# A change to a kernel

A Trainium2 kernel in raw Bass. Each change is traced through the code before it is run; then its result is given, and at the end why.

## The kernel

This version passes the check below. Parts that the changes do not touch are left out, as marked.

~~~python
from contextlib import ExitStack
import concourse.bass as bass
from concourse import mybir
STAGE = 3
F32 = mybir.dt.float32
F32R = mybir.dt.float32r
BF16 = mybir.dt.bfloat16
I32 = mybir.dt.int32
ALU = mybir.AluOpType
ACT = mybir.ActivationFunctionType
X = mybir.AxisListType.X
ds = bass.ds
P = 128
MAGIC = 12582912.0
MASKED = -1.0e30
LN_EPS = 1e-05
def build(nc, A):
    B, N, C = A["x"].shape
    H, DH = 16, C // 16
    TB = N // P
    NT = B * TB
    KC = C // P
# ... lines 23 to 28 left out
    WCH = 4
# ... lines 30 to 33 left out
    I = N // HK
    E, _, F = A["wg"].shape
    J = 2 * P
    JT = J // P
    RJOBS = (2 * NT * P + E * (J - 1)) // J
# ... lines 39 to 41 left out
    out_tok = A["out"].rearrange("b (t p) c -> p (b t) c", p=P)
    wqkv_v = A["w_qkv"].rearrange("(t p) c -> p t c", p=P)
    xg = nc.dram_tensor("xg", (RJOBS, J, C), F32, kind="Internal").ap()
    yg = nc.dram_tensor("yg", (RJOBS, J, C), F32, kind="Internal").ap()
    xg_rows = xg.rearrange("r j c -> (r j) c")
    yg_rows = yg.rearrange("r j c -> (r j) c")
    wproj_v = A["w_proj"].rearrange("(t p) c -> p t c", p=P)
    with ExitStack() as ctx:
        where = [(nc.sbuf_base + 31) // 32 * 32]
        def sb(name, shape, dt=F32):
            size = 4 if dt in (F32, F32R, I32) else 2
            for n in shape[1:]:
                size *= n
            size = (size + 31) // 32 * 32
            where[0] += size
            assert where[0] <= nc.sbuf_usable_end, (name, where[0])
            return nc.alloc_sbuf_tensor_at(name, shape, dt, offset=where[0] - size)
        def sem(name):
            return ctx.enter_context(nc.semaphore(name))
        xs = sb("xs", [P, NT, C])
        ident = sb("ident", [P, P])
# ... lines 63 to 67 left out
        mhalf = sb("mhalf", [P, NT])
        psum = ctx.enter_context(nc.psum_tensor("psum", [P, 8, 512], F32))
# ... lines 70 to 106 left out
        stats = sb("stats", [P, TB, 6])
# ... lines 108 to 118 left out
        after_a = where[0]
        wraw = sb("wraw", [P, WALL, C])
        wtern = sb("wtern", [P, WALL, C], BF16)
        where[0] = after_a
# ... lines 123 to 166 left out
        s_out = sem("s_out")
# ... lines 168 to 176 left out
        def _(sp):
# ... lines 178 to 199 left out
        def _(pool):
# ... lines 201 to 231 left out
            def low_parts(b):
                for k in range(OG // 2):
                    pool.wait_ge(hi_ready, OG // 2 * b + k + 1)
                    part = slice(2 * k, 2 * k + 2)
# ... lines 236 to 241 left out
        def _(act):
# ... lines 243 to 293 left out
        def _(dve):
# ... lines 295 to 315 left out
            for i in range(WALL // WCH):
                part = slice(i * WCH, (i + 1) * WCH)
# ... lines 318 to 336 left out
                step(b, "scale", nc.vector.tensor_scalar(qs[:], qs_r[:], 127.0, None, ALU.mult))
# ... lines 338 to 356 left out
            def residual(b):
                for t in range(TB):
                    dve.wait_ge(proj_ps, TB * b + t + 1)
                    row = xs[:, ds(TB * b + t, 1), :].rearrange("p a c -> p (a c)")
# ... lines 361 to 365 left out
                ins.then_inc(own_sem["stats"], 1)
                dve.wait_ge(own_sem["stats"], b + 1)
            def variance(b):
# ... lines 369 to 371 left out
                nc.vector.tensor_scalar(ve[:], mv[:, :, 1], LN_EPS, None, ALU.add).then_inc(var_ready, 1)
            def normalise(b):
# ... lines 374 to 378 left out
                for t in range(TB):
                    row = xs[:, ds(TB * b + t, 1), :].rearrange("p a c -> p (a c)")
                    ins = nc.vector.tensor_scalar(row, resid[:, t, :], mv[:, t, 0:1], rstd[:, t:t + 1], ALU.subtract, ALU.mult)
                ins.then_inc(x1_done, 1)
            def attention_rows(b):
# ... lines 384 to 404 left out
                nc.vector.tensor_scalar(aq[:], attn[:], MAGIC, 127.0, ALU.subtract, ALU.min).then_inc(aq_ready, 1)
# ... lines 406 to 427 left out
        def _(pe):
            mm = nc.tensor.matmul
            pe.wait_ge(s_wsum, 1)
            mm(psum[:, 0, 0:2], ones[:], wtot[:], start=True, stop=True).then_inc(s_wtot_ps, 1)
# ... lines 432 to 559 left out
        where[0] = mark_b
# ... lines 561 to 578 left out
        where[0] = max(end_b, end_a)
# ... lines 580 to 602 left out
        with nc.Block() as block:
            @block.sync
            def _(sp):
# ... lines 606 to 615 left out
                if STAGE == 2:
                    sp.wait_ge(x2_done, 1)
                    sp.dma_start(out_tok, xs[:]).then_inc(s_out, 16)
                    sp.wait_ge(s_out, 16)
            @block.gpsimd
            def _(pool):
# ... lines 622 to 630 left out
                def low_part(h, e, first):
                    pool.wait_ge(kvh_ready, h + 1)
                    if not first:
                        pool.wait_ge(y_ps, h - 1)
                    nc.gpsimd.tensor_tensor(kvl[e][:].rearrange("p k n -> p (k n)"), kv[e][:].rearrange("p a n -> p (a n)"),
                                            kvh[e][:].rearrange("p k n -> p (k n)").bitcast(F32), ALU.subtract).then_inc(kvl_ready, 1)
# ... lines 637 to 649 left out
            def _(act):
                for u in range(NT):
                    b, hc = u // 2, u % 2
                    act.wait_ge(cT_ps, u + 1)
                    nc.scalar.activation(cT[:, :, b, hc * P:(hc + 1) * P], psum[:, (2 * u) % 8, :].rearrange("p (k n) -> p k n", n=P),
                                         ACT.Copy).then_inc(cT_done, 1)
                act.wait_ge(cT_done, NT)
                def squares(h, e, first):
# ... lines 658 to 660 left out
                    nc.scalar.activation(kv[e][:, :, 0:I], a[:, :, ds(I * h, I)], ACT.Square).then_inc(kv_sq, 1)
                def high_part(h, e, first):
                    act.wait_ge(kv_sq, h + 1)
                    act.wait_ge(kv_ready, h + 1)
                    if not first:
                        act.wait_ge(y_ps, h - 1)
                    nc.scalar.activation(kvh[e][:].rearrange("p k n -> p (k n)"), kv[e][:].rearrange("p a n -> p (a n)"),
                                         ACT.Copy).then_inc(kvh_ready, 1)
# ... lines 669 to 679 left out
                nc.scalar.activation(g2[:], lnv2[:], ACT.Exp, scale=-0.5).then_inc(g2_ready, 1)
            @block.vector
            def _(dve):
# ... lines 683 to 692 left out
                def scale_by_q(h, e, first):
# ... lines 694 to 698 left out
                    for s in range(I):
                        ys = y[:, :, :, off[s]:off[s] + I - s]
                        last = (I - s - 1) * (I + 1) + 1
# ... lines 702 to 717 left out
                for u in range(NT):
                    dve.wait_ge(yT_ps, u + 1)
                    nc.vector.tensor_tensor(xs[:, u, :], xs[:, u, :], conv_out_bank(u), ALU.add).then_inc(res2, 1)
# ... lines 721 to 724 left out
                nc.vector.bn_stats(stats2[:, NT - 1, :], xs[:, NT - 1, :]).then_inc(own2, 1)
# ... lines 726 to 730 left out
                nc.vector.tensor_scalar(ve2[:], mv2[:, :, 1], LN_EPS, None, ALU.add).then_inc(own2, 1)
# ... lines 732 to 736 left out
                nc.vector.tensor_scalar(n1[:], n2[:], -0.5, 1.5, ALU.mult, ALU.add).then_inc(own2, 1)
# ... lines 738 to 744 left out
            def _(pe):
                mm = nc.tensor.matmul
# ... lines 747 to 786 left out
        UNITS = E + A["sg"].shape[1] // F
        assert UNITS == E + 2
        FT = [(f, min(P, F - f)) for f in range(0, F, P)]
# ... lines 790 to 811 stand in the diff
        keys = sb("keys", [P, NT, E])
        rest = sb("rest", [P, NT, E])
        one1 = sb("one1", [P, NT, E])
        one2 = sb("one2", [P, NT, E])
        both = sb("both", [P, NT, E])
        slots = sb("slots", [P, NT, E])
        before_t = sb("before_t", [P, NT, E])
        count = sb("count", [P, E])
        jobs_e = sb("jobs_e", [P, E])
        end_e = sb("end_e", [P, E])
# ... lines 822 to 849 stand in the diff
        rt_ready = sem("rt_ready")
        lg_ps = sem("lg_ps")
# ... lines 852 to 858 left out
        s_stg = [sem("s_stg_g"), sem("s_stg_u"), sem("s_stg_d")]
        s_row = [sem("s_row0"), sem("s_row1")]
# ... lines 861 to 868 stand in the diff
        hh_ready = sem("hh_ready")
        hl_ready = sem("hl_ready")
        dn_ps = sem("dn_ps")
# ... lines 872 to 907 stand in the diff
                return [(slice(0, P), slice(0, F // P)), (slice(0, F % P), slice(F // P, NF))]
# ... lines 909 to 971 stand in the diff
                pool.wait_ge(slot_ready, 1)
                for t in range(NT):
                    for w in range(2):
# ... lines 975 to 1033 stand in the diff
                def link(ins):
                    chain3[0] += 1
                    ins.then_inc(own3, 1)
                    dve.wait_ge(own3, chain3[0])
# ... lines 1038 to 1059 stand in the diff
                    link(tr(tot, ex[:], X, ALU.add))
                    link(nc.vector.reciprocal(rtot, tot))
                    link(tt(gates[:], ex[:], over(rtot), ALU.mult))
# ... lines 1063 to 1074 left out
                    tt(both[:], one1[:], one2[:], ALU.add).then_inc(both_ready, 1)
                    link(tt(tot, top, top2, ALU.add))
                    link(tsc(tot, tot, 1e-20, None, ALU.add))
# ... lines 1078 to 1083 stand in the diff
                    dve.wait_ge(pre_ps, 1)
                    for t in range(1, NT):
                        link(tt(before_t[:, t, :], before_t[:, t - 1, :], total[:, t - 1, :], ALU.add))
# ... lines 1087 to 1100 left out
                    link(tt(slots[:], slots[:], per_expert(base_e[:]), ALU.add))
                    link(tt(keys[:], slots[:], one1[:], ALU.mult))
                    link(tr(slot_f[:, 0, :], keys[:], X, ALU.add))
# ... lines 1104 to 1114 stand in the diff
                        part = slice(t * P, (t + 1) * P)
                        ins = nc.vector.tensor_tensor(xl[e][:, :, part], psum[:, TR + t, :].rearrange("p (k n) -> p k n", n=P),
                                                      xh[e][:, :, part].bitcast(F32), ALU.subtract)
# ... lines 1118 to 1187 stand in the diff
                pe.wait_ge(s_r, 16)
                for k in range(KC):
# ... lines 1190 to 1212 stand in the diff
                    mm(psum[:, LG, 2 * NT * E:3 * NT * E], ones[:], both[:].rearrange("p t e -> p (t e)"), start=True, stop=True)\
                        .then_inc(pre_ps, 1)
                def turn_rows(m, e):
                    pe.wait_ge(s_row[e], 8 * m + 16 - 8 * e)
                    for t in range(JT):
# ... lines 1218 to 1264 stand in the diff
def kernel(**inputs):
    import numpy as _np
    import concourse.bacc as _bacc
# ... lines 1268 to 1279 left out
~~~

## The check

Each version is built for the chip and then run in the instruction-level simulator with its race detector on. The run must end, and the outputs must be finite and agree with the reference within bounds. A version can fail by a data race, a semaphore race, a deadlock, NaN or inf, wrong values, a read of memory that it has not written, or a refusal by the build. The simulator fills memory that was never written with NaN and refuses most reads of bytes that still belong to an earlier tile.

## Change 1, to the kernel above

~~~diff
--- before.py
+++ after.py
@@ -790,22 +790,29 @@
         NF = len(FT)
         where[0] = mark_b
         stg = [sb("stg_g", [P, KC, F]), sb("stg_u", [P, KC, F]), sb("stg_d", [P, NF, C])]
-        wh = [[sb(f"wh_g{i}", [P, KC, F], F32R), sb(f"wh_u{i}", [P, KC, F], F32R), sb(f"wh_d{i}", [P, NF, C], F32R)] for i in range(2)]
-        wl = [[sb(f"wl_g{i}", [P, KC, F], F32R), sb(f"wl_u{i}", [P, KC, F], F32R), sb(f"wl_d{i}", [P, NF, C], F32R)] for i in range(2)]
+        over_sets, wh, wl = where[0], [], []
+        for i in range(2):
+            wh.append([sb(f"wh_g{i}", [P, KC, F], F32R), sb(f"wh_u{i}", [P, KC, F], F32R), sb(f"wh_d{i}", [P, NF, C], F32R)])
+            wl.append([sb(f"wl_g{i}", [P, KC, F], F32R), sb(f"wl_u{i}", [P, KC, F], F32R), sb(f"wl_d{i}", [P, NF, C], F32R)])
+            if i == 0:
+                end_set = where[0]
+        end_sets, where[0] = where[0], over_sets
+        got = [sb(f"got{i}", [P, JT, 2, C]) for i in range(2)]
+        fin = [sb(f"fin{i}", [P, JT, C]) for i in range(2)]
+        assert where[0] <= end_set
+        where[0] = end_sets
         sil = sb("sil", [P, NF, J])
         hr = sb("hr", [P, NF, J])
-        hh = sb("hh", [P, NF, J], F32R)
-        hl = sb("hl", [P, NF, J], F32R)
+        hh = [sb(f"hh{i}", [P, NF, J], F32R) for i in range(2)]
+        hl = [sb(f"hl{i}", [P, NF, J], F32R) for i in range(2)]
         xrow = [sb(f"xrow{i}", [P, JT, C]) for i in range(2)]
         xh = [sb(f"xh{i}", [P, KC, J], F32R) for i in range(2)]
         xl = [sb(f"xl{i}", [P, KC, J], F32R) for i in range(2)]
         yout = sb("yout", [P, JT, C])
         acc = sb("acc", [P, NT, C])
-        fin = sb("fin", [P, JT, C])
         rin = sb("rin", [E, C])
         rth = sb("rth", [P, KC, E], F32R)
         rtl = sb("rtl", [P, KC, E], F32R)
-        at_got = where[0]
         lg = sb("lg", [P, NT, E])
         ex = sb("ex", [P, NT, E])
         gates = sb("gates", [P, NT, E])
@@ -822,28 +829,26 @@
         base_e = sb("base_e", [P, E])
         le = sb("le", [P, RJOBS, E])
         exp_of = sb("exp_of", [P, RJOBS])
-        routing_end, where[0] = where[0], at_got
-        got = sb("got", [P, JT, 2, C])
-        where[0] = max(where[0], routing_end)
         exp_i = sb("exp_i", [P, RJOBS], I32)
         slot_f = sb("slot_f", [P, 2, NT])
         slot_i = sb("slot_i", [P, 2, NT], I32)
         gate = sb("gate", [P, 2, NT])
         t16 = [sb(f"t16_{i}", [P, NT]) for i in range(6)]
-        mv3 = sb("mv3", [P, JT, 2])
         stats3 = sb("stats3", [P, JT, 6])
-        ve3 = sb("ve3", [P, JT])
+        mv3 = [sb(f"mv3{i}", [P, JT, 2]) for i in range(2)]
+        ve3 = [sb(f"ve3{i}", [P, JT]) for i in range(2)]
         g3 = sb("g3", [P, JT])
         m1 = sb("m1", [P, JT])
         m2 = sb("m2", [P, JT])
-        rstd3 = sb("rstd3", [P, JT])
+        rstd3 = [sb(f"rstd3{i}", [P, JT]) for i in range(2)]
+        shift3 = [sb(f"shift3{i}", [P, JT]) for i in range(2)]
         NA = NT // JT
-        FIRST_B = NA + RJOBS
-        NJ = FIRST_B + NA
+        NE = 6
+        FIRST_R = NA + NE
+        FIRST_B = FIRST_R + RJOBS
+        NJ = FIRST_B + NA - NE
+        LAST_SET = RJOBS + 2
         TR, LG, DN = 5, 7, 3
-        c0_ps = sem("c0_ps")
-        c0_hi = sem("c0_hi")
-        c0_lo = sem("c0_lo")
         s_r = sem("s_r")
         rt_ps = sem("rt_ps")
         rth_ready = sem("rth_ready")
@@ -861,8 +866,10 @@
         xt_ps = sem("xt_ps")
         xh_ready = sem("xh_ready")
         xl_ready = sem("xl_ready")
-        whi_ready = sem("whi_ready")
-        wlo_ready = sem("wlo_ready")
+        whi_gu = sem("whi_gu")
+        wlo_gu = sem("wlo_gu")
+        whi_d = sem("whi_d")
+        wlo_d = sem("wlo_d")
         gu_ps = sem("gu_ps")
         sil_ready = sem("sil_ready")
         hr_ready = sem("hr_ready")
@@ -872,36 +879,54 @@
         down_out = sem("down_out")
         y_copied = sem("y_copied")
         s_y = sem("s_y")
-        s_got = sem("s_got")
+        s_got = [sem("s_got0"), sem("s_got1")]
         got_used = sem("got_used")
-        ownf = {n: sem("ownf_" + n) for n in ("a", "b", "stats", "m1", "m2", "m3", "m4")}
+        own_f = {n: sem("own_f_" + n) for n in ("sum", "stats", "aggr", "m1", "m2", "m3", "m4")}
         ve3_ready = sem("ve3_ready")
         g3_ready = sem("g3_ready")
+        shift_ready = sem("shift_ready")
         fin_ready = sem("fin_ready")
         with nc.Block() as block:
-            def passes(eng, job, between=None):
-                job(0, 0, 0, "a", 0, False)
-                if between is not None:
-                    between()
-                job(1, 1, 0, "a", 1, False)
+            class Job:
+                def __init__(self, kind, c, m, e, wset, wp, own_d=False, next_gu=False):
+                    self.kind, self.c, self.m, self.e, self.wset, self.wp = kind, c, m, e, wset, wp
+                    self.own_d, self.next_gu = own_d, next_gu
+            def job_a(c, e):
+                return Job("a", c, c, e, 0, 0, next_gu=isinstance(c, int) and c == NA - 1)
+            def job_s(c, e):
+                fixed = isinstance(c, int)
+                return Job("s", c, c + NA, (NA + e) % 2, 1, 1, own_d=fixed and c == 0, next_gu=fixed and c == NE - 1)
+            def job_r(c, e):
+                return Job("r", c, c + FIRST_R, (FIRST_R + e) % 2, c + 2, e, own_d=True, next_gu=True)
+            def job_b(c):
+                return Job("b", c, FIRST_B + c - NE, (FIRST_B + c - NE) % 2, LAST_SET, LAST_SET % 2, own_d=(c == NE))
+            def passes(eng, job, after_a=None, after_s=None, before_last=None):
+                job(job_a(0, 0), None)
+                job(job_a(1, 1), job_a(0, 0))
                 with eng.Fori(1, NA // 2 - 1) as i:
                     for e in range(2):
-                        job(2 * i + e, e, 0, "a", 2 * i + e, False)
-                job(NA - 2, 0, 0, "a", NA - 2, False)
-                job(NA - 1, 1, 0, "a", NA - 1, True)
-                job(NA, 0, 1, "r", 0, True)
+                        job(job_a(2 * i + e, e), job_a(2 * i + e - 1, 1 - e))
+                job(job_a(NA - 2, 0), job_a(NA - 3, 1))
+                job(job_a(NA - 1, 1), job_a(NA - 2, 0))
+                if after_a is not None:
+                    after_a()
+                job(job_s(0, 0), job_a(NA - 1, 1))
+                if after_s is not None:
+                    after_s()
+                with eng.Fori(0, (NE - 2) // 2) as i:
+                    for e in range(2):
+                        job(job_s(2 * i + 1 + e, 1 - e), job_s(2 * i + e, e))
+                job(job_s(NE - 1, 1), job_s(NE - 2, 0))
+                job(job_r(0, 0), job_s(NE - 1, 1))
                 with eng.Fori(0, RJOBS // 2) as i:
                     for e in range(2):
-                        job(2 * i + NA + 1 + e, 1 - e, 2 * i + 2 + e, "r", 2 * i + 1 + e, True)
-                job(FIRST_B, 1, RJOBS + 1, "b", 0, False)
-                with eng.Fori(0, NA // 2 - 1) as i:
-                    for e in range(2):
-                        job(2 * i + FIRST_B + 1 + e, e, RJOBS + 1, "b", 2 * i + 1 + e, False)
-                job(NJ - 1, (NJ - 1) % 2, RJOBS + 1, "b", NA - 1, False)
-            def last(m):
-                return isinstance(m, int) and m == NJ - 1
-            def w_parity(kind, e):
-                return {"a": 0, "r": 1 - e, "b": (RJOBS + 1) % 2}[kind]
+                        job(job_r(2 * i + 1 + e, 1 - e), job_r(2 * i + e, e))
+                job(job_b(NE), job_r(RJOBS - 1, 0))
+                for c in range(NE + 1, NA):
+                    job(job_b(c), job_b(c - 1))
+                job(None, job_b(NA - 1))
+            def last(j):
+                return isinstance(j.m, int) and j.m == NJ - 1
             def split_rows(i):
                 if i < 2:
                     return [(slice(0, P), slice(0, KC))]
@@ -909,63 +934,87 @@
             @block.sync
             def _(sp):
                 sp.dma_start(rin[:], A["router"]).then_inc(s_r, 16)
-                def load_weights(wn, first, wg, wu, wd):
-                    for i, w in enumerate((wg, wu, wd)):
-                        if not first:
-                            sp.wait_ge(wlo_ready, 3 * (wn - 1) + i + 1)
-                        if i < 2:
-                            sp.dma_start(stg[i][:], w.rearrange("(k p) f -> p k f", p=P)).then_inc(s_stg[i], 16)
-                        else:
-                            full = F // P
-                            sp.dma_start(stg[2][:, 0:full, :], w[0:full * P, :].rearrange("(k p) c -> p k c", p=P)).then_inc(s_stg[2], 16)
-                            sp.dma_start(stg[2][0:F - full * P, full, :], w[full * P:F, :]).then_inc(s_stg[2], 16)
-                def shared(wn, u, first):
-                    f = slice(u * F, (u + 1) * F)
-                    load_weights(wn, first, A["sg"][:, f], A["su"][:, f], A["sd"][f, :])
-                def routed(wn, r):
-                    e = sp.value_load(exp_i[0:1, ds(r, 1)], min_val=0, max_val=E - 1)
-                    row = lambda name: A[name][ds(e, 1)].rearrange("a p f -> (a p) f")
-                    load_weights(wn, False, row("wg"), row("wu"), row("wd"))
+                def gate_up(n, wg, wu):
+                    for i, w in enumerate((wg, wu)):
+                        if not (isinstance(n, int) and n == 0):
+                            sp.wait_ge(wlo_gu, 2 * (n - 1) + i + 1)
+                        sp.dma_start(stg[i][:], w.rearrange("(k p) f -> p k f", p=P)).then_inc(s_stg[i], 16)
+                def down_weights(n, wd):
+                    if not (isinstance(n, int) and n == 0):
+                        sp.wait_ge(wlo_d, n)
+                    full = F // P
+                    sp.dma_start(stg[2][:, 0:full, :], wd[0:full * P, :].rearrange("(k p) c -> p k c", p=P)).then_inc(s_stg[2], 16)
+                    sp.dma_start(stg[2][0:F - full * P, full, :], wd[full * P:F, :]).then_inc(s_stg[2], 16)
+                def expert(r):
+                    return sp.value_load(exp_i[0:1, ds(r, 1)], min_val=0, max_val=E - 1)
+                def part(name, e):
+                    return A[name][ds(e, 1)].rearrange("a p f -> (a p) f")
+                def routed_gate_up(r):
+                    e = expert(r)
+                    gate_up(r + 2, part("wg", e), part("wu", e))
+                def routed_down(r):
+                    down_weights(r + 2, part("wd", expert(r)))
+                def shared_gate_up(n, u):
+                    gate_up(n, A["sg"][:, u * F:(u + 1) * F], A["su"][:, u * F:(u + 1) * F])
+                def shared_down(n, u):
+                    down_weights(n, A["sd"][u * F:(u + 1) * F, :])
                 def rows_of_tokens(m, e, c):
                     if not (isinstance(m, int) and m < 2):
                         sp.wait_ge(xt_ps, m - 1)
                     sp.dma_start(xrow[e][:], xs[:, ds(JT * c, JT), :]).then_inc(s_row[e], 16)
-                def rows_of_slots(m, e, r):
-                    sp.wait_ge(xt_ps, m - 1)
-                    sp.dma_start(xrow[e][:], xg[ds(r, 1)].rearrange("a (t p) c -> p (a t) c", p=P)).then_inc(s_row[e], 16)
+                def rows_of_slots(r, e):
+                    sp.wait_ge(xt_ps, r + FIRST_R - 1)
+                    buf = (FIRST_R + e) % 2
+                    sp.dma_start(xrow[buf][:], xg[ds(r, 1)].rearrange("a (t p) c -> p (a t) c", p=P)).then_inc(s_row[buf], 16)
                 def store(r):
                     sp.wait_ge(y_copied, r + 1)
                     sp.dma_start(yg[ds(r, 1)].rearrange("a (t p) c -> p (a t) c", p=P), yout[:]).then_inc(s_y, 16)
-                shared(0, 0, True)
-                for m in range(2):
-                    rows_of_tokens(m, m, m)
+                shared_gate_up(0, 0)
+                rows_of_tokens(0, 0, 0)
+                shared_down(0, 0)
+                rows_of_tokens(1, 1, 1)
+                shared_gate_up(1, 1)
+                shared_down(1, 1)
                 with sp.Fori(1, NA // 2) as i:
                     for e in range(2):
                         rows_of_tokens(2 * i + e, e, 2 * i + e)
+                with sp.Fori(0, NE // 2) as i:
+                    for e in range(2):
+                        rows_of_tokens(2 * i + NA + e, (NA + e) % 2, 2 * i + e)
                 sp.wait_ge(slot_ready, 1)
-                routed(1, 0)
+                routed_gate_up(0)
+                routed_down(0)
                 sp.wait_ge(s_scat, 16 * 2 * NT)
                 for r in range(3):
-                    rows_of_slots(NA + r, r % 2, r)
-                routed(2, 1)
-                with sp.Fori(0, (RJOBS - 3) // 2) as i:
-                    for e in range(2):
-                        rows_of_slots(2 * i + NA + 3 + e, 1 - e, 2 * i + 3 + e)
-                        routed(2 * i + 3 + e, 2 * i + 2 + e)
-                        store(2 * i + e)
-                rows_of_tokens(FIRST_B, 1, 0)
-                routed(RJOBS, RJOBS - 1)
-                store(RJOBS - 3)
-                rows_of_tokens(FIRST_B + 1, 0, 1)
-                shared(RJOBS + 1, 1, False)
-                store(RJOBS - 2)
-                rows_of_tokens(FIRST_B + 2, 1, 2)
+                    rows_of_slots(r, r % 2)
+                routed_gate_up(1)
+                def beside(r, e):
+                    fixed = isinstance(r, int)
+                    if not fixed or r + 3 < RJOBS:
+                        rows_of_slots(r + 3, 1 - e)
+                    elif r + 3 - RJOBS < NA - NE:
+                        m = FIRST_R + r + 3
+                        rows_of_tokens(m, m % 2, NE + r + 3 - RJOBS)
+                    if not fixed or r + 2 < RJOBS:
+                        routed_gate_up(r + 2)
+                    elif r + 2 == RJOBS:
+                        shared_gate_up(LAST_SET, 1)
+                    if not fixed or r + 1 < RJOBS:
+                        routed_down(r + 1)
+                    else:
+                        shared_down(LAST_SET, 1)
+                    if not (fixed and r == 0):
+                        store(r - 1)
+                beside(0, 0)
+                with sp.Fori(0, (RJOBS - 4) // 2) as i:
+                    for e in range(2):
+                        beside(2 * i + 1 + e, 1 - e)
+                for r in range(2 * ((RJOBS - 4) // 2) + 1, RJOBS):
+                    beside(r, r % 2)
                 store(RJOBS - 1)
                 for c in range(NA):
-                    if c + 3 < NA:
-                        rows_of_tokens(FIRST_B + c + 3, c % 2, c + 3)
                     sp.wait_ge(fin_ready, c + 1)
-                    sp.dma_start(out_tok[:, JT * c:JT * (c + 1), :], fin[:]).then_inc(s_out, 16)
+                    sp.dma_start(out_tok[:, JT * c:JT * (c + 1), :], fin[c % 2][:]).then_inc(s_out, 16)
                 sp.wait_ge(s_out, 16 * NA)
             @block.gpsimd
             def _(pool):
@@ -975,59 +1024,72 @@
                         nc.gpsimd.indirect_dma_start(out=xg_rows, out_offset=bass.IndirectOffsetOnAxis(slot_i[:, w, t:t + 1], 0),
                                                      in_=xs[:, t, :], in_offset=None).then_inc(s_scat, 16)
                 pool.wait_ge(s_y, 16 * RJOBS)
-                for c in range(NA):
-                    if c:
-                        pool.wait_ge(got_used, c)
+                def fetch(c):
                     for t in range(JT):
                         for w in range(2):
-                            nc.gpsimd.indirect_dma_start(out=got[:, t, w, :], out_offset=None, in_=yg_rows,
+                            nc.gpsimd.indirect_dma_start(out=got[c % 2][:, t, w, :], out_offset=None, in_=yg_rows,
                                                          in_offset=bass.IndirectOffsetOnAxis(slot_i[:, w, JT * c + t:JT * c + t + 1], 0))\
-                              .then_inc(s_got, 16)
+                              .then_inc(s_got[c % 2], 16)
+                fetch(0)
+                fetch(1)
+                for c in range(NA):
                     pool.wait_ge(ve3_ready, c + 1)
-                    nc.gpsimd.tensor_tensor(g3[:], ve3[:], mhalf[:, 0:JT], ALU.pow).then_inc(g3_ready, 1)
+                    if c:
+                        pool.wait_ge(own_f["m4"], c)
+                    nc.gpsimd.tensor_tensor(g3[:], ve3[c % 2][:], mhalf[:, 0:JT], ALU.pow).then_inc(g3_ready, 1)
+                    if c + 2 < NA:
+                        pool.wait_ge(got_used, c + 1)
+                        fetch(c + 2)
             @block.scalar
             def _(act):
                 act.wait_ge(rt_ps, 1)
                 nc.scalar.activation(rth[:], psum[:, LG, 0:KC * E].rearrange("p (k e) -> p k e", e=E), ACT.Copy).then_inc(rth_ready, 1)
-                for t in range(NT):
-                    act.wait_ge(c0_ps, t + 1)
-                    if t >= 4:
-                        act.wait_ge(lg_ps, t - 3)
-                    nc.scalar.activation(xh[t % 2][:, :, t // 2 % 2 * P:(t // 2 % 2 + 1) * P],
-                                         psum[:, t % 4, :].rearrange("p (k n) -> p k n", n=P), ACT.Copy).then_inc(c0_hi, 1)
                 def exponentials():
                     act.wait_ge(lg_ready, 1)
                     nc.scalar.activation(ex[:], lg[:], ACT.Exp).then_inc(ex_ready, 1)
-                def high_weights(wn, e, i):
-                    act.wait_ge(s_stg[i], (16 if i < 2 else 32) * (wn + 1))
+                def high_part(n, e, i):
+                    act.wait_ge(s_stg[i], (16 if i < 2 else 32) * (n + 1))
                     for r, k in split_rows(i):
                         ins = nc.scalar.activation(wh[e][i][r, k, :], stg[i][r, k, :], ACT.Copy)
-                    ins.then_inc(whi_ready, 1)
+                    ins.then_inc(whi_gu if i < 2 else whi_d, 1)
                 def high_rows(m, e):
                     act.wait_ge(xt_ps, m + 1)
                     nc.scalar.activation(xh[e][:].rearrange("p k (t n) -> p t k n", n=P),
                                          psum[:, TR:TR + JT, :].rearrange("p t (k n) -> p t k n", n=P), ACT.Copy).then_inc(xh_ready, 1)
-                def job(m, e, wn, kind, c, splits):
-                    for f, (_, w) in enumerate(FT):
-                        act.wait_ge(gu_ps, NF * m + f + 1)
+                def job(j, prev):
+                    for f, (_, w) in enumerate(FT if j else ()):
+                        act.wait_ge(gu_ps, NF * j.m + f + 1)
                         nc.scalar.activation(sil[0:w, f, :], psum[0:w, f, 0:J], ACT.Silu).then_inc(sil_ready, 1)
-                        act.wait_ge(hr_ready, NF * m + f + 1)
-                        if not (isinstance(m, int) and m == 0):
-                            act.wait_ge(dn_ps, JT * m)
-                        nc.scalar.activation(hh[0:w, f, :], hr[0:w, f, :], ACT.Copy).then_inc(hh_ready, 1)
-                        if f == 0 and not last(m):
-                            high_rows(m + 1, 1 - e)
-                        if splits:
-                            high_weights(wn + 1, 1 - w_parity(kind, e), f)
-                    if kind == "r":
-                        act.wait_ge(dn_ps, JT * m + JT)
-                        if not (isinstance(c, int) and c == 0):
-                            act.wait_ge(s_y, 16 * c)
+                        act.wait_ge(hr_ready, NF * j.m + f + 1)
+                        if not (isinstance(j.m, int) and j.m < 2):
+                            act.wait_ge(dn_ps, JT * (j.m - 1))
+                        nc.scalar.activation(hh[j.e][0:w, f, :], hr[0:w, f, :], ACT.Copy).then_inc(hh_ready, 1)
+                        if f == 0 and not last(j):
+                            high_rows(j.m + 1, 1 - j.e)
+                        if f > 0 and j.next_gu:
+                            high_part(j.wset + 1, 1 - j.wp, f - 1)
+                    if j and j.own_d:
+                        high_part(j.wset, j.wp, 2)
+                    if prev and prev.kind == "r":
+                        act.wait_ge(dn_ps, JT * prev.m + JT)
+                        if not (isinstance(prev.c, int) and prev.c == 0):
+                            if isinstance(prev.c, int):
+                                act.wait_ge(s_y, 16 * prev.c)
+                            else:
+                                act.wait_ge(s_y, 16 * prev.c)
                         nc.scalar.activation(yout[:], psum[:, DN:DN + JT, :], ACT.Copy).then_inc(y_copied, 1)
                 for i in range(3):
-                    high_weights(0, 0, i)
+                    high_part(0, 0, i)
                 high_rows(0, 0)
-                passes(act, job, between=exponentials)
+                passes(act, job, after_a=exponentials)
+                for c in range(NA):
+                    act.wait_ge(shift_ready, c + 1)
+                    if c >= 2:
+                        pass
+                    for t in range(JT):
+                        f = fin[c % 2][:, t, :]
+                        ins = nc.scalar.activation(f, f, ACT.Identity, bias=shift3[c % 2][:, t:t + 1], scale=rstd3[c % 2][:, t:t + 1])
+                    ins.then_inc(fin_ready, 1)
             @block.vector
             def _(dve):
                 chain3 = [0]
@@ -1038,22 +1100,17 @@
                 dve.wait_ge(rth_ready, 1)
                 nc.vector.tensor_tensor(rtl[:], psum[:, LG, 0:KC * E].rearrange("p (k e) -> p k e", e=E), rth[:].bitcast(F32),
                                         ALU.subtract).then_inc(rt_ready, 1)
-                for t in range(NT):
-                    half = slice(t // 2 % 2 * P, (t // 2 % 2 + 1) * P)
-                    dve.wait_ge(c0_hi, t + 1)
-                    nc.vector.tensor_tensor(xl[t % 2][:, :, half], psum[:, t % 4, :].rearrange("p (k n) -> p k n", n=P),
-                                            xh[t % 2][:, :, half].bitcast(F32), ALU.subtract).then_inc(c0_lo, 1)
                 def over(a):
                     return a.unsqueeze(2).to_broadcast([P, NT, E])
                 def per_expert(a):
                     return a.unsqueeze(1).to_broadcast([P, NT, E])
                 def flat(a):
                     return a[:].rearrange("p t e -> p (t e)")
-                def route():
-                    tt, tr, tsc = nc.vector.tensor_tensor, nc.vector.tensor_reduce, nc.vector.tensor_scalar
-                    top, tot, rtot, k1, k2, top2 = (t[:] for t in t16)
+                tt, tr, tsc = nc.vector.tensor_tensor, nc.vector.tensor_reduce, nc.vector.tensor_scalar
+                top, tot, rtot, k1, k2, top2 = (t[:] for t in t16)
+                def choose():
                     pl = psum[:, LG, 0:NT * E].rearrange("p (t e) -> p t e", e=E)
-                    dve.wait_ge(lg_ps, NT)
+                    dve.wait_ge(lg_ps, NA)
                     link(tr(top, pl, X, ALU.max))
                     tt(lg[:], pl, over(top), ALU.subtract).then_inc(lg_ready, 1)
                     dve.wait_ge(ex_ready, 1)
@@ -1078,6 +1135,7 @@
                     link(nc.vector.reciprocal(rtot, tot))
                     tt(gate[:, 0, :], top, rtot, ALU.mult)
                     link(tt(gate[:, 1, :], top2, rtot, ALU.mult))
+                def place():
                     within = psum[:, LG, NT * E:2 * NT * E].rearrange("p (t e) -> p t e", e=E)
                     total = psum[:, LG, 2 * NT * E:3 * NT * E].rearrange("p (t e) -> p t e", e=E)
                     link(nc.vector.memset(before_t[:, 0, :], 0.0))
@@ -1104,11 +1162,11 @@
                     link(tt(keys[:], slots[:], one2[:], ALU.mult))
                     link(tr(slot_f[:, 1, :], keys[:], X, ALU.add))
                     nc.vector.tensor_copy(slot_i[:], slot_f[:]).then_inc(slot_ready, 1)
-                def low_weights(wn, e, i):
-                    dve.wait_ge(whi_ready, 3 * wn + i + 1)
+                def low_part(n, e, i):
+                    dve.wait_ge(whi_gu if i < 2 else whi_d, 2 * n + i + 1 if i < 2 else n + 1)
                     for r, k in split_rows(i):
                         ins = nc.vector.tensor_tensor(wl[e][i][r, k, :], stg[i][r, k, :], wh[e][i][r, k, :].bitcast(F32), ALU.subtract)
-                    ins.then_inc(wlo_ready, 1)
+                    ins.then_inc(wlo_gu if i < 2 else wlo_d, 1)
                 def low_rows(m, e):
                     dve.wait_ge(xh_ready, m + 1)
                     for t in range(JT):
@@ -1118,70 +1176,82 @@
                     ins.then_inc(xl_ready, 1)
                 def row(a, t):
                     return a[:, ds(t, 1), :].rearrange("p a c -> p (a c)")
-                def job(m, e, wn, kind, c, splits):
-                    first = isinstance(m, int) and m == 0
+                def hidden(j):
                     for f, (_, w) in enumerate(FT):
-                        dve.wait_ge(sil_ready, NF * m + f + 1)
-                        if not first:
-                            dve.wait_ge(hl_ready, NF * m + f + 1 - NF)
+                        dve.wait_ge(sil_ready, NF * j.m + f + 1)
+                        if not (isinstance(j.m, int) and j.m == 0):
+                            dve.wait_ge(hl_ready, NF * j.m + f + 1 - NF)
                         nc.vector.tensor_tensor(hr[0:w, f, :], sil[0:w, f, :], psum[0:w, f, J:2 * J], ALU.mult).then_inc(hr_ready, 1)
-                        dve.wait_ge(hh_ready, NF * m + f + 1)
-                        nc.vector.tensor_tensor(hl[0:w, f, :], hr[0:w, f, :], hh[0:w, f, :].bitcast(F32), ALU.subtract).then_inc(hl_ready, 1)
-                        if f == 0 and not last(m):
-                            low_rows(m + 1, 1 - e)
-                        if splits:
-                            low_weights(wn + 1, 1 - w_parity(kind, e), f)
-                    if kind == "r":
-                        return
-                    dve.wait_ge(dn_ps, JT * m + JT)
-                    if kind == "a":
-                        for t in range(JT):
-                            ins = nc.vector.tensor_tensor(row(acc, JT * c + t), row(xs, JT * c + t), psum[:, DN + t, :], ALU.add)
-                        ins.then_inc(down_out, 1)
-                        return
-                    if not (isinstance(c, int) and c == 0):
-                        dve.wait_ge(s_out, 16 * c)
-                    f0 = fin
+                        dve.wait_ge(hh_ready, NF * j.m + f + 1)
+                        nc.vector.tensor_tensor(hl[j.e][0:w, f, :], hr[0:w, f, :], hh[j.e][0:w, f, :].bitcast(F32), ALU.subtract)\
+                          .then_inc(hl_ready, 1)
+                        if f == 0 and not last(j):
+                            low_rows(j.m + 1, 1 - j.e)
+                        if f > 0 and j.next_gu:
+                            low_part(j.wset + 1, 1 - j.wp, f - 1)
+                    if j.own_d:
+                        low_part(j.wset, j.wp, 2)
+                def down_into_acc(prev):
+                    dve.wait_ge(dn_ps, JT * prev.m + JT)
                     for t in range(JT):
-                        ins = nc.vector.tensor_tensor(f0[:, t, :], row(acc, JT * c + t), psum[:, DN + t, :], ALU.add)
+                        so_far = xs if prev.kind == "a" else acc
+                        ins = nc.vector.tensor_tensor(row(acc, JT * prev.c + t), row(so_far, JT * prev.c + t), psum[:, DN + t, :], ALU.add)
                     ins.then_inc(down_out, 1)
-                    for w in range(2):
-                        dve.wait_ge(s_got, 16 * 2 * JT * (c + 1))
-                        dve.wait_ge(down_out, NA + c + 1) if w == 0 else dve.wait_ge(ownf["a"], c + 1)
-                        for t in range(JT):
-                            g = gate[:, w, :][:, ds(JT * c + t, 1)]
-                            ins = nc.vector.scalar_tensor_tensor(f0[:, t, :], got[:, t, w, :], g, f0[:, t, :], ALU.mult, ALU.add)
-                        if w == 0:
-                            ins.then_inc(ownf["a"], 1)
-                        else:
-                            ins.then_inc(got_used, 1)
+                def job(j, prev):
+                    if j:
+                        hidden(j)
+                    if j and last(j):
+                        gather_rows(0, 0)
+                        gather_rows(1, 1)
+                    if prev and prev.kind != "r":
+                        down_into_acc(prev)
+                def gather_rows(c, e):
+                    f = fin[e]
+                    fixed = isinstance(c, int)
+                    nth = 8 * JT * c * 2 + (32 * JT if e == 0 else 16 * JT)
+                    dve.wait_ge(s_got[e], nth)
+                    if not (fixed and c < 2):
+                        dve.wait_ge(s_out, 16 * c - 16)
+                    for t in range(JT):
+                        g = gate[:, 0, :][:, ds(JT * c + t, 1)]
+                        ins = nc.vector.scalar_tensor_tensor(f[:, t, :], got[e][:, t, 0, :], g, row(acc, JT * c + t), ALU.mult, ALU.add)
+                    ins.then_inc(own_f["sum"], 1)
+                    dve.wait_ge(own_f["sum"], c + 1)
+                    for t in range(JT):
+                        g = gate[:, 1, :][:, ds(JT * c + t, 1)]
+                        ins = nc.vector.scalar_tensor_tensor(f[:, t, :], got[e][:, t, 1, :], g, f[:, t, :], ALU.mult, ALU.add)
+                    ins.then_inc(got_used, 1)
                     dve.wait_ge(got_used, c + 1)
                     for t in range(JT):
-                        ins = nc.vector.bn_stats(stats3[:, t, :], f0[:, t, :])
-                    ins.then_inc(ownf["stats"], 1)
-                    dve.wait_ge(ownf["stats"], c + 1)
-                    nc.vector.tensor_scalar(m2[:], stats3[:, :, 0], 1.0, None, ALU.mult)
+                        ins = nc.vector.bn_stats(stats3[:, t, :], f[:, t, :])
+                    ins.then_inc(own_f["stats"], 1)
+                    dve.wait_ge(own_f["stats"], c + 1)
+                    if not (fixed and c == 0):
+                        scales(c - 1, 1 - e)
                     for t in range(JT):
-                        ins = nc.vector.bn_aggr(mv3[:, t, :], stats3[:, t, :])
-                    ins.then_inc(ownf["b"], 1)
-                    dve.wait_ge(ownf["b"], c + 1)
-                    nc.vector.tensor_scalar(ve3[:], mv3[:, :, 1], LN_EPS, None, ALU.add).then_inc(ve3_ready, 1)
+                        ins = nc.vector.bn_aggr(mv3[e][:, t, :], stats3[:, t, :])
+                    ins.then_inc(own_f["aggr"], 1)
+                    dve.wait_ge(own_f["aggr"], c + 1)
+                    nc.vector.tensor_scalar(ve3[e][:], mv3[e][:, :, 1], LN_EPS, None, ALU.add).then_inc(ve3_ready, 1)
+                def scales(c, e):
                     dve.wait_ge(g3_ready, c + 1)
-                    nc.vector.tensor_tensor(m1[:], g3[:], g3[:], ALU.mult).then_inc(ownf["m1"], 1)
-                    dve.wait_ge(ownf["m1"], c + 1)
-                    nc.vector.tensor_tensor(m2[:], m1[:], ve3[:], ALU.mult).then_inc(ownf["m2"], 1)
-                    dve.wait_ge(ownf["m2"], c + 1)
-                    nc.vector.tensor_scalar(m1[:], m2[:], -0.5, 1.5, ALU.mult, ALU.add).then_inc(ownf["m3"], 1)
-                    dve.wait_ge(ownf["m3"], c + 1)
-                    nc.vector.tensor_tensor(rstd3[:], m1[:], g3[:], ALU.mult).then_inc(ownf["m4"], 1)
-                    dve.wait_ge(ownf["m4"], c + 1)
-                    for t in range(JT):
-                        ins = nc.vector.tensor_scalar(f0[:, t, :], f0[:, t, :], mv3[:, t, 0:1], rstd3[:, t:t + 1], ALU.subtract, ALU.mult)
-                    ins.then_inc(fin_ready, 1)
+                    nc.vector.tensor_tensor(m1[:], g3[:], g3[:], ALU.mult).then_inc(own_f["m1"], 1)
+                    dve.wait_ge(own_f["m1"], c + 1)
+                    nc.vector.tensor_tensor(m2[:], m1[:], ve3[e][:], ALU.mult).then_inc(own_f["m2"], 1)
+                    dve.wait_ge(own_f["m2"], c + 1)
+                    nc.vector.tensor_scalar(m1[:], m2[:], -0.5, 1.5, ALU.mult, ALU.add).then_inc(own_f["m3"], 1)
+                    dve.wait_ge(own_f["m3"], c + 1)
+                    nc.vector.tensor_tensor(rstd3[e][:], m1[:], g3[:], ALU.mult).then_inc(own_f["m4"], 1)
+                    dve.wait_ge(own_f["m4"], c + 1)
+                    nc.vector.scalar_tensor_tensor(shift3[e][:], mv3[e][:, :, 0], -1.0, rstd3[e][:], ALU.mult, ALU.mult).then_inc(shift_ready, 1)
                 for i in range(3):
-                    low_weights(0, 0, i)
+                    low_part(0, 0, i)
                 low_rows(0, 0)
-                passes(dve, job, between=route)
+                passes(dve, job, after_a=choose, after_s=place)
+                with dve.Fori(1, NA // 2) as i:
+                    for e in range(2):
+                        gather_rows(2 * i + e, e)
+                scales(NA - 1, (NA - 1) % 2)
             @block.tensor
             def _(pe):
                 mm = nc.tensor.matmul
@@ -1190,23 +1260,13 @@
                     ins = nc.tensor.transpose(psum[:, LG, k * E:(k + 1) * E], rin[:, k * P:(k + 1) * P], ident[0:E, 0:E])
                 ins.then_inc(rt_ps, 1)
                 pe.wait_ge(rt_ready, 1)
-                def logits(t):
-                    half = slice(t // 2 % 2 * P, (t // 2 % 2 + 1) * P)
-                    pe.wait_ge(c0_lo, t + 1)
-                    for k in range(KC):
-                        for xx, rr in ((xh, rth), (xl, rth), (xh, rtl)):
-                            ins = mm(psum[:, LG, t * E:(t + 1) * E], xx[t % 2][:, k, half], rr[:, k, :],
-                                     start=(k == 0 and xx is xh and rr is rth), stop=(k == KC - 1 and rr is rtl))
+                def logits(c, e):
+                    for t in range(JT):
+                        for k in range(KC):
+                            for xx, rr in ((xh, rth), (xl, rth), (xh, rtl)):
+                                ins = mm(psum[:, LG, ds((JT * c + t) * E, E)], xx[e][:, k, t * P:(t + 1) * P], rr[:, k, :],
+                                         start=(k == 0 and xx is xh and rr is rth), stop=(k == KC - 1 and rr is rtl))
                     ins.then_inc(lg_ps, 1)
-                for t in range(NT):
-                    if t >= 4:
-                        pe.wait_ge(c0_lo, t - 3)
-                    for k in range(KC):
-                        ins = nc.tensor.transpose(psum[:, t % 4, k * P:(k + 1) * P], xs[:, t, k * P:(k + 1) * P], ident[:])
-                    ins.then_inc(c0_ps, 1)
-                    if t:
-                        logits(t - 1)
-                logits(NT - 1)
                 def prefix():
                     pe.wait_ge(both_ready, 1)
                     mm(psum[:, LG, NT * E:2 * NT * E], below[:], both[:].rearrange("p t e -> p (t e)"), start=True, stop=True)
@@ -1218,47 +1278,53 @@
                         for k in range(KC):
                             ins = nc.tensor.transpose(psum[:, TR + t, k * P:(k + 1) * P], xrow[e][:, t, k * P:(k + 1) * P], ident[:])
                     ins.then_inc(xt_ps, 1)
-                def down_banks_free(kind, c):
-                    start = isinstance(c, int) and c == 0
-                    if kind == "a" and not start:
-                        pe.wait_ge(down_out, c)
-                    elif kind == "r" and start:
-                        pe.wait_ge(down_out, NA)
-                    elif kind == "r":
-                        pe.wait_ge(y_copied, c)
-                    elif kind == "b" and start:
+                def down_banks_free(j):
+                    if j.kind == "r":
+                        if isinstance(j.c, int) and j.c == 0:
+                            pe.wait_ge(down_out, FIRST_R)
+                        else:
+                            pe.wait_ge(y_copied, j.c)
+                    elif j.kind == "b" and j.c == NE:
                         pe.wait_ge(y_copied, RJOBS)
-                    elif kind == "b":
-                        pe.wait_ge(down_out, c + NA)
-                def job(m, e, wn, kind, c, splits):
-                    first = isinstance(m, int) and m == 0
-                    wp = w_parity(kind, e)
-                    pe.wait_ge(xl_ready, m + 1)
-                    if isinstance(m, int) and m in (0, FIRST_B) or kind == "r":
-                        pe.wait_ge(wlo_ready, 3 * wn + 3)
+                    elif j.kind == "a":
+                        if not (isinstance(j.c, int) and j.c == 0):
+                            pe.wait_ge(down_out, j.c)
+                    else:
+                        pe.wait_ge(down_out, j.c + NA)
+                def gate_and_up(j):
+                    pe.wait_ge(xl_ready, j.m + 1)
+                    pe.wait_ge(wlo_gu, 2 * j.wset + 2)
                     for f, (f0, w) in enumerate(FT):
-                        if not first:
-                            pe.wait_ge(hr_ready, NF * m + f + 1 - NF)
+                        if not (isinstance(j.m, int) and j.m == 0):
+                            pe.wait_ge(hr_ready, NF * j.m + f + 1 - NF)
                         for i in range(2):
                             for k in range(KC):
                                 for ww, xx in ((wh, xh), (wh, xl), (wl, xh)):
-                                    ins = mm(psum[0:w, f, i * J:(i + 1) * J], ww[wp][i][:, k, f0:f0 + w], xx[e][:, k, :],
+                                    ins = mm(psum[0:w, f, i * J:(i + 1) * J], ww[j.wp][i][:, k, f0:f0 + w], xx[j.e][:, k, :],
                                              start=(k == 0 and ww is wh and xx is xh), stop=(k == KC - 1 and ww is wl))
                         ins.then_inc(gu_ps, 1)
-                        if f == 0 and not last(m):
-                            turn_rows(m + 1, 1 - e)
+                        if f == 0 and not last(j):
+                            turn_rows(j.m + 1, 1 - j.e)
+                        if f == 0 and j.kind == "a":
+                            logits(j.c, j.e)
+                def down(j):
+                    pe.wait_ge(wlo_d, j.wset + 1)
+                    down_banks_free(j)
                     for f, (f0, w) in enumerate(FT):
-                        pe.wait_ge(hl_ready, NF * m + f + 1)
+                        pe.wait_ge(hl_ready, NF * j.m + f + 1)
                         for t in range(JT):
-                            if f == 0 and t == 0:
-                                down_banks_free(kind, c)
                             for aa, ww in ((hh, wh), (hl, wh), (hh, wl)):
-                                ins = mm(psum[:, DN + t, :], aa[0:w, f, t * P:(t + 1) * P], ww[wp][2][0:w, f, :],
+                                ins = mm(psum[:, DN + t, :], aa[j.e][0:w, f, t * P:(t + 1) * P], ww[j.wp][2][0:w, f, :],
                                          start=(f == 0 and aa is hh and ww is wh), stop=(f == NF - 1 and ww is wl))
                             if f == NF - 1:
                                 ins.then_inc(dn_ps, 1)
+                def job(j, prev):
+                    if j:
+                        gate_and_up(j)
+                    if prev:
+                        down(prev)
                 turn_rows(0, 0)
-                passes(pe, job, between=prefix)
+                passes(pe, job, after_s=prefix)
 _NAMES = {"x": "x", "ctx": "ctx_2048", "w_qkv": "L0_attn_w_qkv", "w_proj": "L0_attn_w_proj", "ssm": "L0_xattn_ssm_kernel",
           "D": "L0_xattn_D", "router": "L0_ffn_router_w", "wg": "L0_ffn_wg", "wu": "L0_ffn_wu", "wd": "L0_ffn_wd",
           "sg": "L0_ffn_sg", "su": "L0_ffn_su", "sd": "L0_ffn_sd"}
~~~

### Trace

1. Hunks in order.
   - Buffers: `wh`/`wl` sets are laid set by set, and `got[0..1]`, `fin[0..1]` lie over set 0. `hh`, `hl`, `mv3`, `ve3`, `rstd3`, `shift3` become pairs.
   - Constants: NE = 6, FIRST_R, FIRST_B, LAST_SET.
   - Semaphores: `c0_*` removed. `whi_ready` and `wlo_ready` split into `_gu` and `_d`. `s_got` paired. `own_f` and `shift_ready` added.
   - `passes` is now pipelined: `job(j, prev)` does gate/up of j, then down of prev.
   - SP: new order of weights, rows and stores (`beside`).
   - Pool: `fetch` runs two chunks ahead. ACT: final affine.
   - DVE: route is cut into `choose`/`place`, plus `hidden`, `down_into_acc`, `gather_rows`, `scales`.
   - PE: logits inside a-jobs, `gate_and_up`, `down`, `down_banks_free`.

2. Shapes. The sizes are not printed, so NT = 16, E = 8 are used as an example: NA = 8, FIRST_R = 14, RJOBS = (4096+2040)//256 = 23, FIRST_B = 37, NJ = 39, LAST_SET = 25. `DN = 3`, `TR = 5`, `LG = 7` leave banks 0-2 for gate/up with NF = 3. Down uses banks 3 and 4.

3. Weight counts. `wlo_gu` gives 2 initially, 4 in a7, 6 in s5, then 2 per r-job up to 52. PE waits `2 * j.wset + 2`, for set 25 equal to 52. `wlo_d` gives 1, then 2 in s0, c+3 in r(c), 26 in b6. PE waits `j.wset + 1`. Both match.

4. Can a weight buffer be overwritten while in use? In r1 (m = 15), `wh[1][2]` is rewritten after `act.wait_ge(dn_ps, JT * (j.m - 1))` = 28, which covers down of s5 (m = 13). Gate/up of the other set is rewritten after `gu_ps` of job j at f ≥ 1, and the Trainium skill's TensorE page states that matmuls complete in program order, so gate/up of j-1 is over. That same dn wait frees `hh[j.e]`, and `hh_ready` passes it on to `hl`.

5. Does SP's order deadlock? `routed_gate_up(1)` waits `wlo_gu` 5 and 6, from s5. s5 needs row m = 14 and the gate and up parts of set 2, all already sent. `beside(0)` needs `xt_ps` 16, from turn_rows(15) in job r0, whose rows and sets 2 and 3 are loaded. `beside(1)` stores r0 after `y_copied` 1, produced at the end of ACT's job(r1, r0). ACT's next copy waits `s_y` 16, posted by that store. No cycle.

6. Transposes: `turn_rows` prints only the `s_row` wait, yet `gate_and_up` first waits `xl_ready` m+1, so banks 5-6 have been read before turn_rows(m+1). Logits read `xh[e]` before the next `gu_ps` that lets ACT rewrite it. DVE's `lg_ps` wait of NA matches one increment per job.

7. Down banks, phase by phase. For a0 no wait; a(c) waits `down_out` c. In the s loop, prev s0 arrives with a register c; the else branch waits `c + NA` = 8 on the first trip, correct. For b6, `j.c` is the int 6: `y_copied` 23. For b7: 7+8 = 15, and 8+6+1 = 15.

8. For r0: which branch does PE take? `passes` calls `job(job_r(0, 0), job_s(NE - 1, 1))`, where down is for s5. r0's down occurs only in the loop `with eng.Fori(0, RJOBS // 2) as i:` as `job(job_r(2 * i + 1 + e, 1 - e), job_r(2 * i + e, e))`. There prev.c is the loop expression `2 * i + e`, not an int, so `isinstance(j.c, int) and j.c == 0` is false. PE runs `pe.wait_ge(y_copied, j.c)` with value 0 at i = 0, e = 0. The wait `down_out` ≥ 14 is never emitted for any job.

9. Does something else order r0's down behind DVE's read of banks 3-4 for s5? DVE in job(r0, s5) does `hidden(j)` first, then `down_into_acc(prev)`, reading `psum[:, DN + t, :]` and raising `down_out` to 14. PE in job(r1, r0) waits:
   - `xl_ready` 16: low_rows(15), inside hidden(r0).
   - `wlo_gu` 8: low_part for set 3, inside hidden(r0).
   - `hr_ready` 43, 44, 45: hidden(r0).
   - `s_row` for m = 16: SP sent it after `xt_ps` 15, independent of the DVE read.
   - `wlo_d` 3: low_part(2, 0, 2), the last instruction of hidden(r0).
   - `hl_ready` 43..45: hidden(r0).
   All come before `down_into_acc(s5)` in DVE's program. Nothing after that read signals PE before its `start=True` matmul into bank 3.

10. Could ACT supply the edge? ACT's job r0 waits on `hr_ready` and on dn; no wait there depends on `down_out`. The edge is missing: a TensorE write and a VectorE read of banks 3 and 4 are unordered. PE's long gate/up of r1 probably lets the read finish first, so the numbers likely stay right, but only by timing. The PSUM page gives such a meeting in one bank × quadrant as a collision.

11. Remaining places.
   - `got`/`fin` over set 0: Pool waits `s_y` 16·23, after r22 (set 24, parity 0) is finished; b uses parity 1.
   - `s_got[e]`: c = 0 gives 64, c = 1 gives 32+32 = 64, c = 2 gives 128, c = 3 gives 96+32 = 128; four DMAs of 16 per fetch.
   - `s_out` at 16(c-1): could a second store fill it? Store c-1 needs `shift_ready` c, raised by `scales(c - 1, ...)` called after this wait in the same gather, so no.
   - `g3`: Pool waits `m4` c before rewriting.
   - ACT's `s_y` with register 0 is harmless, since `yout` has no earlier store.

12. Weighing. The schedule is deadlock-free and its arithmetic holds. The one fault is the lost `down_out` ≥ FIRST_R wait at r0, because the first routed down is issued with a register index. The race detector, which looks for ordering, should meet it on the first trip of the routed loop, before any output is compared. The forecast is a data race on PSUM banks 3-4 between PE and DVE.

Verdict before the run: it fails with a data race (chance of passing: 7 in 100).

### Result

The version failed with a data race.

~~~text
PsumBankConflict: PSUM bank conflict (core 0): PE WRITE(psum) and the earlier DVE READ(psum) both use PSUM bank 3, partitions 0-31, and nothing orders them: the earlier instruction is DVE instruction #1370 and engine PE is only synchronized with DVE instructions through #1369.
Prior Instruction I-4578 : DVE TensorTensor wait:S[dn_ps]>=28 out=[dt.float32@acc_2829_set+5120:[[8192, 128], [1, 512]]] in=[dt.float32@acc_2829_set+5120:[[8192, 128], [1, 512]], dt.float32@psum_set+1536:[[4096, 128], [1, 512]]] op=AluOpType.add 
Current Instruction I-6526 :  PE Matmult wait:S[hl_ready]>=R[PE_tmp_6523] out=[dt.float32@psum_set+1536:[[4096, 128], [1, 512]]] in=[dt.float32r@wh_d0_2802_set:[[1536, 128], [1, 512]], dt.float32r@hh0_2818_set:[[768, 128], [1, 128]]] start_tensor_calc=True stop_tensor_calc=False tile_size=(128, 128) tile_position=(0, 0) 
~~~

## Trying a fix

Steps 8 and 9 found this fault: PE I-6526, waiting on `hl_ready`, writes bank 3 for r0, while DVE #1370, I-4578 with `dn_ps` ≥ 28, reads it for s5. Every routed down must wait for `down_out` ≥ FIRST_R, because r0 carries a register index.

~~~diff
--- before.py
+++ after.py
@@ -1281,8 +1281,6 @@
                 def down_banks_free(j):
                     if j.kind == "r":
-                        if isinstance(j.c, int) and j.c == 0:
-                            pe.wait_ge(down_out, FIRST_R)
-                        else:
-                            pe.wait_ge(y_copied, j.c)
+                        pe.wait_ge(down_out, FIRST_R)
+                        pe.wait_ge(y_copied, j.c)
                     elif j.kind == "b" and j.c == NE:
                         pe.wait_ge(y_copied, RJOBS)
~~~

The a-jobs and s-jobs raise `down_out` NA + NE times, which is FIRST_R, so r0 now waits for DVE's last read of both down banks. DVE needs only the down of s5, which PE issues earlier, so no cycle arises. Later trips find the count reached, and `y_copied` still orders them. Further increments come only in the b phase. The remaining risk is a fault in the final gather or normalisation that the stop hid. Chance of passing: 85 in 100.

The patched version passed the check.

The run confirms that the restored wait removes the reported conflict; the patched version was not run on a chip. It cures the fault and gives up no part of the change. "Every routed down must wait" is too wide: r0 alone needs the count. Every later down comes after r0's in PE's program, so the repeated waits find it reached and add no order.

## Why change 1 failed

The write that overwrites a PSUM bank must be ordered after the last read of the old data. The Trainium skill's PSUM page makes a TensorE write meeting a VectorE read in one bank × quadrant a hardware error, and an early write would also destroy s5's sum. Before the change, `job(NA, 0, 1, "r", 0, True)` passed a literal 0, which reached `pe.wait_ge(down_out, NA)`.

On a chip, harm is possible if timing brings the two together; not run.

The trace in hindsight. The forecast was right. Step 8 decided it, by seeing that r0 reaches `down` only with a register index. Step 9 placed the DVE edges before the read, and the message agrees. One clause is too wide: step 5 says that set 3 is loaded when `beside(0)` waits for `xt_ps` 16, but only its gate and up parts have been issued. Its down part follows in `routed_down(1)`. r0 does not need it, so the conclusion stands. Step 2 took NT = 16, E = 8 as an example: acc's row of 8192 confirms NT, and `wh_d0`'s row of 1536 confirms NF = 3, while E, and so RJOBS = 23, stays unprinted. Step 10's remark that the read "probably" finishes first is a guess, not run. The deadlock, `s_got`, `s_out` and overlay checks of steps 5 and 11 fit the pass of the patched version, which keeps those lines.

To carry over. When a loop is software-pipelined and waits are chosen at build time by `isinstance(c, int) and c == 0`, check that the first item still gets the wait that it needs, also when it arrives as the previous job with a loop index. Passing it as a Python integer is one way; issuing the wait for every item, as the patch does, is another.
